# A change to a kernel

A Trainium2 kernel in Tile for eight cores. Each change is traced through the code before it is run; then its result is given, and at the end why.

## The inputs

From the reference program:

~~~python
kernel_name = 'mk_xattn_ffn_d2_seqx_r8_440429'
~~~

The reference program's inputs, by name, type and shape, before any split over the cores:

~~~text
x: bfloat16 [32, 64, 512]
ctx_4096: bfloat16 [32, 64, 512]
L0_xattn_Wq: bfloat16 [64, 64]
L0_xattn_bq: bfloat16 [64]
L0_xattn_Wk: bfloat16 [64, 64]
L0_xattn_bk: bfloat16 [64]
L0_xattn_Wv: bfloat16 [64, 64]
L0_xattn_bv: bfloat16 [64]
L0_xattn_Wo: bfloat16 [64, 64]
L0_xattn_bo: bfloat16 [64]
L0_ffn_W_gate: bfloat16 [512, 8]
L0_ffn_b_gate: bfloat16 [8]
L0_ffn_W_e: bfloat16 [8, 512, 512]
L0_ffn_b_e: bfloat16 [8, 512]
L1_xattn_Wq: bfloat16 [512, 512]
L1_xattn_Wk: bfloat16 [512, 128]
L1_xattn_Wv: bfloat16 [512, 128]
L1_xattn_Wo: bfloat16 [512, 512]
L1_ffn_w_gate: bfloat16 [1376, 512]
L1_ffn_b_gate: bfloat16 [1376]
L1_ffn_w_up: bfloat16 [1376, 512]
L1_ffn_b_up: bfloat16 [1376]
L1_ffn_w_down: bfloat16 [512, 1376]
L1_ffn_b_down: bfloat16 [512]
~~~

## The kernel

This version passes the check below. Parts that the changes do not touch are left out, as marked.

~~~python
import ml_dtypes
import numpy as np
from concourse.replica_groups import get_cc_xor_peer_info
from concourse import mybir
import concourse.bass as bass
ALL = ("core_a", "core_b", "hbm")
GROUPS = [list(range(8))]
def input_shard_spec():
    return {
        "x": (ALL, None, None),
        "ctx_4096": (ALL, None, None),
        "L1_ffn_w_down": (ALL, None),
# ... lines 13 to 29 left out
def kernel(tc, ins, outs):
    nc = tc.nc
    BF = mybir.dt.bfloat16
    F32 = mybir.dt.float32
    U32 = mybir.dt.uint32
    ACTF = mybir.ActivationFunctionType
    OP = mybir.AluOpType
    AX = mybir.AxisListType.X
    V, S, G, T = nc.vector, nc.scalar, nc.gpsimd, nc.tensor
# ... lines 39 to 42 left out
    with ExitStack() as es:
        cp = es.enter_context(tc.tile_pool(name="cp", bufs=1))
        wk = es.enter_context(tc.tile_pool(name="wk", bufs=2))
        psm = es.enter_context(tc.psum_pool(name="psm", bufs=2))
        pp = es.enter_context(tc.psum_pool(name="pp", bufs=1))
        def one(name, dt=F32, tag="A1"):
            pool, tag = (psm, "mm") if tag == "mm" else (pp, tag)
            return pool.tile([128, 512 if dt == F32 else 1024], dt, name=name, tag=tag)
        def two(name, tag):
            return pp.tile([128, 2, 512], F32, name=name, tag=tag)
        C1 = ("A1", "B1")
        C2 = ("A2", "B2")
        brow = cp.tile([128, 512], BF, name="brow")
        browq = cp.tile([128, 256], BF, name="browq")
        browd = cp.tile([128, 512], BF, name="browd")
        V.memset(browq[:], 0.0)
        rows = cp.tile([24, 128], BF, name="rows")
# ... lines 60 to 63 left out
        xb = cp.tile([128, 2, 512], BF, name="xb")
        nc.sync.dma_start(out=xb[:], in_=ins["x"].rearrange("(t b) s l -> (b s) t l", t=2))
        tab = cp.tile([128, 160], BF, name="tab")
# ... lines 67 to 83 left out
        for i, n in enumerate(("v", "o")):
            G.dma_start(
                out=rows[22 + i : 23 + i, :].rearrange("p (a o) -> p a o", a=2),
                in_=ins[f"L0_xattn_b{n}"][None, None, :].to_broadcast([1, 2, 64]),
# ... lines 88 to 90 left out
        rows2 = cp.tile([24, 128], BF, name="rows2")
        gun = cp.tile([128, 11, 128], BF, name="gun")
        dnn = cp.tile([64, 1376], BF, name="dnn")
        wk1 = cp.tile([128, 4, 128], BF, name="wk1")
        wv1 = cp.tile([128, 4, 128], BF, name="wv1")
        we = [cp.tile([128, 4, 512], BF, name=f"we{e}") for e in range(8)]
        wq1 = cp.tile([128, 4, 512], BF, name="wq1")
        wo1 = cp.tile([128, 4, 512], BF, name="wo1")
        def load_we(e):
            nc.sync.dma_start(out=we[e][:], in_=ins["L0_ffn_W_e"][e].rearrange("(c p) h -> p c h", p=128))
        nc.sync.dma_start(out=wk1[:], in_=ins["L1_xattn_Wk"].rearrange("(c p) e -> p c e", p=128))
        nc.sync.dma_start(out=wv1[:], in_=ins["L1_xattn_Wv"].rearrange("(c p) e -> p c e", p=128))
        load_we(0)
        nc.sync.dma_start(out=wg[:], in_=ins["L0_ffn_W_gate"].rearrange("(c p) e -> p c e", p=128))
        nc.sync.dma_start(out=bgt[:], in_=ins["L0_ffn_b_gate"][None, :].to_broadcast([128, 8]))
        nc.sync.dma_start(out=brow[0:8, :], in_=ins["L0_ffn_b_e"][:, :])
        for e in range(1, 4):
            load_we(e)
        for i, n in enumerate(("gate", "up")):
            w = ins[f"L1_ffn_w_{n}"]
            cond = (pid < 4) if i == 0 else (pid >= 4)
            nc.sync.dma_start(out=gun[:, 0:10, :], in_=w[0:1280, :].rearrange("(j p) h -> p j h", p=128), cond=cond)
            nc.sync.dma_start(out=gun[0:96, 10, :], in_=w[1280:1376, :], cond=cond)
        nc.sync.dma_start(out=dnn[:], in_=ins["L1_ffn_w_down"][:, :])
        for e in range(4, 8):
            load_we(e)
        nc.sync.dma_start(out=wq1[:], in_=ins["L1_xattn_Wq"].rearrange("(c p) h -> p c h", p=128))
        nc.sync.dma_start(out=wo1[:], in_=ins["L1_xattn_Wo"].rearrange("(c p) h -> p c h", p=128))
        def W(shape, dt, name, key, bufs=1):
            return wk.tile(shape, dt, name=f"{name}_{key}", tag=f"{name}_{key}", bufs=bufs)
        def ln_stats(src, key):
            st = W([128, 6], F32, "st", key)
            V.bn_stats(st[:], src)
            mv = W([128, 2], F32, "mv", key)
            V.bn_aggr(mv[:], st[:])
            ve = W([128, 1], F32, "ve", key)
            V.tensor_scalar(ve[:], mv[:, 1:2], 1e-5, None, OP.add)
            rs = W([128, 1], F32, "rs", key)
            ins_rs = G.tensor_tensor(rs[:], ve[:], mhalf[:, 0:1], OP.pow)
            return mv, rs, ins_rs.ins
        def ln_apply(src, dt, st, key):
            mv, rs, _ = st
            xn = W([128, 512], dt, "xn", key)
            V.tensor_scalar(xn[:], src, mv[:, 0:1], rs[:], OP.subtract, OP.mult)
            return xn
        def layernorm(src, dt, key):
            return ln_apply(src, dt, ln_stats(src, key), key)
        ident = tab[:, 0:128]
        PTbd = [cp.tile([128, 8, 128], BF, name=f"PTbd{t}") for t in range(2)]
        vaug = [cp.tile([128, 8, 65], BF, name=f"vaug{t}") for t in range(2)]
        mt0 = [cp.tile([128, 128], BF, name=f"mt0{t}") for t in range(2)]
        mt1 = [cp.tile([128, 128], BF, name=f"mt1{t}") for t in range(2)]
        wT = cp.tile([128, 4, 128], BF, name="wT")
        ohe = cp.tile([128, 10, 128], BF, name="ohe")
# ... lines 145 to 150 stand in the diff
        identf = cp.tile([128, 128], F32, name="identf")
        vbd = cp.tile([128, 4, 8, 2, 17], BF, name="vbd")
        cT = cp.tile([128, 4, 256], BF, name="cT")
        Kbd = cp.tile([128, 4, 4, 2, 64], BF, name="Kbd")
        x1 = [cp.tile([128, 512], F32, name=f"x1_{t}") for t in range(2)]
        x2 = [cp.tile([128, 512], F32, name=f"x2_{t}") for t in range(2)]
        x3 = [cp.tile([128, 512], F32, name=f"x3_{t}") for t in range(2)]
        gut = cp.tile([128, 1376], BF, name="gut")
        dnt = cp.tile([128, 11, 64], BF, name="dnt")
        gua = cp.tile([128, 8, 1376], BF, name="gua")
# ... lines 161 to 166 stand in the diff
            pwv = p[:, 0:256].rearrange("p (w o) -> p w o", w=4)
            V.tensor_copy(wT[0:64, lo : lo + 2, 0:64], pwv[0:64, lo : lo + 2])
            V.tensor_copy(wT[64:128, lo : lo + 2, 64:128], pwv[64:128, lo : lo + 2])
        kT = [None, None]
        qT = [None, None]
        nm0 = [None, None]
        def l0_q(t, xn):
            pq = one("pq", F32, "A1")
            for c in range(4):
                T.matmul(pq[:, c * 128 : c * 128 + 128], xn[:, c * 128 : c * 128 + 128], wT[:, 0, :], start=True, stop=False)
                T.matmul(pq[:, c * 128 : c * 128 + 128], ohe[:, 9, :], browq[:, 0:128], start=False, stop=True)
            qT[t] = W([128, 4, 2, 64], BF, "qT", t)
            V.tensor_copy(qT[t][:].rearrange("p c b o -> p (c b o)"), pq[:])
        def l0_k(t):
            pk = one("pk", F32, "mm")
            for c in range(4):
                T.matmul(pk[:, c * 128 : c * 128 + 128], cb[:, t, c * 128 : c * 128 + 128], wT[:, 1, :], start=True, stop=False)
                T.matmul(pk[:, c * 128 : c * 128 + 128], ohe[:, 9, :], browq[:, 128:256], start=False, stop=True)
            kT[t] = W([128, 4, 2, 64], BF, "kT", t)
            S.copy(kT[t][:].rearrange("p c b o -> p (c b o)"), pk[:])
        def l0_v(t):
            pv = one("pv", F32, "mm")
            T.matmul(pv[:], wT[:, 2, :], cb[:, t, :], start=True, stop=True)
            S.activation(vaug[t][:, :, 0:64], pv[:].rearrange("p (h k) -> p h k", h=8), ACTF.Identity, bias=bcol0[:, 0:1])
        def l0_scores(t):
            sc = two("sc", C2[t])
            for hp in range(2):
                r = slice(hp * 64, hp * 64 + 64)
                for c in range(4):
                    for b in range(2):
                        T.matmul(sc[b * 64 : b * 64 + 64, hp, c * 64 : c * 64 + 64], qT[t][r, c, b, :], kT[t][r, c, b, :], start=True, stop=True)
            V.tensor_reduce(
                mt0[t][:].rearrange("p (hp z) -> p hp z", hp=2)[:, :, 0:4],
                sc[:, :, 0:256].rearrange("p hp (c e) -> p hp c e", c=4),
                axis=AX,
                op=OP.max,
            )
        def l0_max(t):
            pm = one("pm", BF, C1[t])
            T.transpose(pm[:, 0:128], mt0[t][:], ident)
            nm0[t] = W([128, 128], BF, "nm", t)
            V.tensor_scalar(nm0[t][:], pm[:, 0:128], -1.0, None, OP.mult)
        def l0_exp(t):
            stp = two("stp", C2[t])
            for hp in range(2):
                r = slice(hp * 64, hp * 64 + 64)
                for c in range(4):
                    for b in range(2):
                        o = stp[b * 64 : b * 64 + 64, hp, c * 64 : c * 64 + 64]
                        T.matmul(o, sel0[r, c, :], nm0[t][r, b * 64 : b * 64 + 64], start=True, stop=False)
                        T.matmul(o, kT[t][r, c, b, :], qT[t][r, c, b, :], start=False, stop=True)
            for b in range(2):
                r = slice(b * 64, b * 64 + 64)
                S.activation(
                    PTbd[t][r, :, b * 64 : b * 64 + 64].rearrange("p (c hp) d -> p hp c d", hp=2),
                    stp[r, :, 0:256].rearrange("p hp (c d) -> p hp c d", c=4),
                    ACTF.Exp,
                    scale=0.125,
                )
        def l0_pv(t):
            oo = two("oo", C2[t])
            for h in range(8):
                T.matmul(oo[:, h // 4, (h % 4) * 65 : (h % 4) * 65 + 65], PTbd[t][:, h, :], vaug[t][:, h, :], start=True, stop=True)
            oov = oo[:, :, 0:260].rearrange("p a (h k) -> p a h k", k=65)
            rc = W([128, 2, 4, 1], F32, "rc", t)
            V.reciprocal(rc[:], oov[:, :, :, 64:65])
            xh = W([128, 512], BF, "xh", t)
            V.tensor_tensor(
                xh[:].rearrange("p (a h k) -> p a h k", a=2, h=4),
                oov[:, :, :, 0:64],
                rc[:].to_broadcast([128, 2, 4, 64]),
                OP.mult,
            )
            return xh
        def l0_out(t, xh):
            py = one("py", F32, C1[t])
            T.matmul(py[:], wT[:, 3, :], xh[:], start=True, stop=True)
            V.scalar_tensor_tensor(x1[t][:], py[:], bcol0[:, 1:2], xb[:, t, :], OP.add, OP.add)
        def kv_ctx(t):
            pc = one("pc", BF, "mm")
            for c in range(4):
                T.transpose(pc[:, c * 128 : c * 128 + 128], cb[:, t, c * 128 : c * 128 + 128], ident)
            S.copy(cT[:, :, t * 128 : t * 128 + 128], pc[:, 0:512].rearrange("p (c k) -> p c k", c=4))
        def kv_k(c2):
            pk1 = one("pk1", F32, "mm")
            for cc_ in range(2):
                c = 2 * c2 + cc_
                for d in range(4):
                    T.matmul(
                        pk1[:, cc_ * 256 : cc_ * 256 + 256],
                        wkr[:, d, 2 * c : 2 * c + 2, :, :].rearrange("p a b e -> p (a b e)"),
                        cT[:, d, :],
                        start=d == 0,
                        stop=d == 3,
                    )
            for j in range(2):
                S.mul(
                    Kbd[:, 2 * c2 : 2 * c2 + 2, :, j, :],
                    pk1[:].rearrange("p (c b k) -> p c b k", c=2, b=4),
                    jm[:, j : j + 1],
                )
        def kv_v():
            pv1 = one("pv1", F32, "mm")
            for b in range(4):
                for half in range(2):
                    for d in range(4):
                        T.matmul(
                            pv1[half * 64 : half * 64 + 64, b * 128 : b * 128 + 128],
                            cT[:, d, b * 64 : b * 64 + 64],
                            wv1[:, d, :],
                            start=d == 0,
                            stop=d == 3,
                        )
# ... lines 280 to 297 stand in the diff
                T.transpose(pd[0:m, j * 64 : j * 64 + 64], dnn[:, j * 128 : j * 128 + m], ident[0:64, 0:64])
            S.copy(dnt[:, 0:10, :], pd[:, 0:640].rearrange("p (j h) -> p j h", j=10))
            S.copy(dnt[0:96, 10, :], pd[0:96, 640:704])
        mk = [None, None]
# ... lines 302 to 308 stand in the diff
            xnT = W([128, 4, 128], BF, "xnTm", t)
            S.copy(xnT[:].rearrange("p c k -> p (c k)"), pt[:])
            xlo = W([128, 4, 128], BF, "xlo", t)
            V.tensor_tensor(xlo[:].rearrange("p c k -> p (c k)"), pt[:], xnT[:].rearrange("p c k -> p (c k)"), OP.subtract)
            xnTm[t] = xnT
            return xlo
        def moe_mask(t, xlo):
            pl = one("pl", F32, C1[t])
            for i, xp in enumerate((xnTm[t], xlo)):
                for c in range(4):
                    T.matmul(pl[:, 0:8], xp[:, c, :], wg[:, c, :], start=i + c == 0, stop=i + c == 4)
            lg = W([128, 8], F32, "lg", t)
            V.tensor_tensor(lg[:], pl[:, 0:8], bgt[:], OP.add)
            mx = W([128, 8], F32, "mx", t)
            V.max(mx[:], lg[:])
            mi = W([128, 8], U32, "mi", t)
            V.max_index(mi[:], mx[:], lg[:])
            mf = W([128, 2], F32, "mf", t)
            V.tensor_copy(mf[:], mi[:, 0:2])
            m0 = W([128, 8], F32, "m0", t)
            V.tensor_scalar(m0[:], jm[:, 2:10], mf[:, 0:1], None, OP.is_equal)
            mk[t] = W([128, 8], F32, "mk", t)
            V.scalar_tensor_tensor(mk[t][:], jm[:, 2:10], mf[:, 1:2], m0[:], OP.is_equal, OP.add)
        def moe_mm(t, e, pre=None):
            pz = psm.tile([128, 512], F32, name="pz", tag="mm")
            T.matmul(pz[:], ohe[:, e, :], brow[:], start=True, stop=False)
            for c in range(4):
# ... lines 336 to 342 stand in the diff
            elif e < 7:
                na = W([128, 512], BF, "na", t, 3)
                V.tensor_tensor(na[:], macc[t][:], r[:], OP.add)
                if e == 6:
                    V.scalar_tensor_tensor(x2[t][:], na[:], 0.5, x1[t][:], OP.mult, OP.add)
# ... lines 348 to 558 stand in the diff
            for arm in tc.SwitchCoreId([mybir.EngineType.Pool, mybir.EngineType.SP], n=512):
                me = arm.logical % 8
# ... lines 561 to 587 stand in the diff
~~~

## The check

Each version is built for the chip and then run in the instruction-level simulator with its race detector on. The run must end, and the outputs must be finite and agree with the reference within bounds. A version can fail by a data race, a semaphore race, a deadlock, NaN or inf, wrong values, a read of memory that it has not written, or a refusal by the build. The simulator fills memory that was never written with NaN and refuses most reads of bytes that still belong to an earlier tile. Tile gives a tile its slot at its first write; tiles of one tag take their slots in the order in which the code first writes them, while other ready work may be reordered; a deadlock over slots is found when the kernel is built.

## Change 1, to the kernel above

~~~diff
--- before.py
+++ after.py
@@ -145,6 +145,7 @@
         sel0 = cp.tile([128, 4, 64], BF, name="sel0")
         bcol0 = cp.tile([128, 2], F32, name="bcol0")
         bcol = cp.tile([128, 24], F32, name="bcol")
+        bhalf = cp.tile([128, 11], F32, name="bhalf")
         jm = cp.tile([128, 10], F32, name="jm")
         wkr = cp.tile([128, 4, 8, 4, 16], BF, name="wkr")
         sel1 = cp.tile([128, 4, 128], BF, name="sel1")
@@ -161,6 +162,7 @@
         dna = cp.tile([128, 8, 704], BF, name="dna")
         ya = cp.tile([128, 2, 7, 512], BF, name="ya")
         zcol = tab[:, 142:143]
+        dnv = dna[:].rearrange("p r (j h) -> p j r h", j=11)
         def w_transpose(p, i):
             T.transpose(p[:, i * 64 : i * 64 + 64], wdup[:, i, :, :].rearrange("p a b -> p (a b)"), ident[0:64, 0:64])
         def w_evict(p, lo):
@@ -280,18 +282,19 @@
             for half in range(2):
                 r = slice(half * 64, half * 64 + 64)
                 S.copy(vbd[r, :, :, half, 0:16], pv1[r, :].rearrange("p (b k d) -> p b k d", b=4, k=8))
-        def ffn_prep():
-            pb2 = one("pb2", BF, "A1")
-            T.transpose(pb2[:, 0:24], rows2[:], ident[0:24, 0:24])
-            V.tensor_copy(bcol[:], pb2[:, 0:24])
-            for k in range(2):
-                pg = one("pg", BF, "A1")
-                for j in range(8 * k, min(11, 8 * k + 8)):
-                    m = 128 if j < 10 else 96
-                    T.transpose(pg[:, (j % 8) * 128 : (j % 8) * 128 + m], gun[0:m, j, :], ident[0:m, 0:m])
-                n = 1024 if k == 0 else 352
-                S.copy(gut[:, 1024 * k : 1024 * k + n], pg[:, 0:n])
-            G.tensor_copy(dnt[:, 10, :], tab[:, 142:143].to_broadcast([128, 64]))
+        def prep_gu(k):
+            if k == 0:
+                pb2 = one("pb2", BF, "A1")
+                T.transpose(pb2[:, 0:24], rows2[:], ident[0:24, 0:24])
+                V.tensor_copy(bcol[:], pb2[:, 0:24])
+                V.tensor_scalar(bhalf[:], bcol[:, 0:11], 0.5, None, OP.mult)
+            pg = one("pg", BF, C1[k])
+            for j in range(8 * k, min(11, 8 * k + 8)):
+                m = 128 if j < 10 else 96
+                T.transpose(pg[:, (j % 8) * 128 : (j % 8) * 128 + m], gun[0:m, j, :], ident[0:m, 0:m])
+            n = 1024 if k == 0 else 352
+            S.copy(gut[:, 1024 * k : 1024 * k + n], pg[:, 0:n])
+        def prep_dn():
             pd = one("pd", BF, "A1")
             for j in range(11):
                 m = 128 if j < 10 else 96
@@ -302,7 +305,7 @@
         xnTm = [None, None]
         macc = [None, None]
         def moe_in(t, st):
-            xn = ln_apply(x1[t][:], F32, st, f"m{t}")
+            xn = ln_apply(x1[t][:], F32, st, "m")
             pt = one("pt", F32, C1[t])
             for c in range(4):
                 T.transpose(pt[:, c * 128 : c * 128 + 128], xn[:, c * 128 : c * 128 + 128], identf[:])
@@ -336,7 +339,7 @@
                 T.matmul(pz[:], xnTm[t][:, c, :], we[e][:, c, :], start=False, stop=c == 3)
             return pz
         def moe_acc(t, e, pz):
-            r = W([128, 512], BF, "r", t, 3)
+            r = W([128, 512], BF, "r", t, 4)
             S.activation(r[:], pz[:], ACTF.Relu, scale=mk[t][:, e : e + 1])
             if e == 0:
                 macc[t] = r
@@ -348,211 +351,153 @@
                 macc[t] = na
             else:
                 V.scalar_tensor_tensor(x2[t][:], r[:], 0.5, x2[t][:], OP.mult, OP.add)
-        ENG = mybir.EngineType
-        with tc.manual_schedule(engines={ENG.PE, ENG.DVE, ENG.Activation}):
-            V.memset(wT[:], 0.0)
-            for t in range(2):
-                V.memset(mt0[t][:], 0.0)
-                V.memset(vaug[t][:, :, 64:65], 1.0)
-            V.memset(PTbd[0][:], 0.0)
-            V.tensor_copy(ohe[:, 9, :], tab[:, 159:160].to_broadcast([128, 128]))
-            sa0 = ln_stats(xb[:, 0, :], "a0")
-            with tc.issue_after(sa0[2]):
-                G.tensor_copy(sel0[:], tab[:, 128:132][:, :, None].to_broadcast([128, 4, 64]))
-            pw = one("pw", BF, "A1")
-            w_transpose(pw, 0)
-            w_transpose(pw, 1)
-            w_evict(pw, 0)
-            S.copy(ohe[:, 0:9, :], tab[:, 150:159][:, :, None].to_broadcast([128, 9, 128]))
-            S.copy(PTbd[1][:].rearrange("p h d -> p (h d)"), zcol.to_broadcast([128, 1024]))
-            xna0 = ln_apply(xb[:, 0, :], BF, sa0, "a0")
-            sa1 = ln_stats(xb[:, 1, :], "a1")
-            with tc.issue_after(sa1[2]):
-                G.tensor_copy(jm[:], tab[:, 140:150])
-                for g in range(4):
-                    G.tensor_copy(wkr[:, :, :, g, :], wk1[:].rearrange("p c (k d) -> p c k d", k=8))
-                G.tensor_copy(vbd[:].rearrange("p b k j d -> p (b k j d)"), zcol.to_broadcast([128, 1088]))
-                G.memset(vbd[0:64, :, :, 0, 16:17], 1.0)
-                G.memset(vbd[64:128, :, :, 1, 16:17], 1.0)
-                G.tensor_copy(identf[:], tab[:, 0:128])
-                G.tensor_copy(rows2[:], tab[0:24, 142:143].to_broadcast([24, 128]))
-                G.tensor_copy(browd[:], zcol.to_broadcast([128, 512]))
-                G.tensor_copy(sel1[:].rearrange("p c (j k) -> p (c j) k", j=2), tab[:, 132:140][:, :, None].to_broadcast([128, 8, 64]))
-                for t in range(2):
-                    G.tensor_copy(mt1[t][:], zcol.to_broadcast([128, 128]))
-            nc.sync.dma_start(out=browd[8:9, :], in_=ins["L1_ffn_b_down"][None, :])
-            for i, n in enumerate(("gate", "up")):
-                src = ins[f"L1_ffn_b_{n}"]
-                nc.sync.dma_start(out=rows2[11 * i : 11 * i + 10, :], in_=src[0:1280].rearrange("(j p) -> j p", p=128))
-                nc.sync.dma_start(out=rows2[11 * i + 10 : 11 * i + 11, 0:96], in_=src[1280:1376][None, :])
-            l0_q(0, xna0)
-            pw2 = one("pw2", BF, "B1")
-            w_transpose(pw2, 2)
-            w_transpose(pw2, 3)
-            l0_k(0)
-            w_evict(pw2, 2)
-            xna1 = ln_apply(xb[:, 1, :], BF, sa1, "a1")
-            pb = one("pb", BF, "B1")
-            T.transpose(pb[:, 0:24], rows[:], ident[0:24, 0:24])
-            V.tensor_copy(bcol0[:], pb[:, 22:24])
-            l0_v(0)
-            l0_scores(0)
-            kv_ctx(0)
-            kv_ctx(1)
-            l0_max(0)
-            l0_exp(0)
-            l0_q(1, xna1)
-            xh0 = l0_pv(0)
-            l0_k(1)
-            l0_out(0, xh0)
-            l0_v(1)
-            sm0 = ln_stats(x1[0][:], "m0")
-            kv_k(0)
-            l0_scores(1)
-            kv_k(1)
-            l0_max(1)
-            xlo0 = moe_in(0, sm0)
-            l0_exp(1)
-            pz0 = moe_mm(0, 0)
-            moe_mask(0, xlo0)
-            xh1 = l0_pv(1)
-            pz1 = moe_mm(0, 1)
-            moe_acc(0, 0, pz0)
-            l0_out(1, xh1)
-            moe_acc(0, 1, pz1)
-            sm1 = ln_stats(x1[1][:], "m1")
-            kv_v()
-        ffn_prep()
-        for e in range(2, 8):
-            moe_acc(0, e, moe_mm(0, e))
-        def moe(t):
-            xlo = moe_in(t, sm1)
-            moe_mask(t, xlo)
-            for e in range(8):
-                moe_acc(t, e, moe_mm(t, e))
-        def attn1(t):
-            xn = layernorm(x2[t][:], BF, f"c{t}")
-            pt = one("pt1", BF, "A1")
+        qT1 = [None, None]
+        nm1 = [None, None]
+        PT1 = [None, None]
+        oo1 = [None, None]
+        def a_in(t, st):
+            xn = ln_apply(x2[t][:], BF, st, f"c{t}")
+            pt = one("pt1", BF, C1[t])
             for c in range(4):
                 T.transpose(pt[:, c * 128 : c * 128 + 128], xn[:, c * 128 : c * 128 + 128], ident)
-            xnT = W([128, 4, 128], BF, "xnTa", t, 1)
+            xnT = W([128, 4, 128], BF, "xnTa", t)
             V.tensor_copy(xnT[:].rearrange("p c k -> p (c k)"), pt[:, 0:512])
-            pq = one("pq1", F32, "A1")
+            return xnT
+        def a_q(t, xnT):
+            pq = one("pq1", F32, C1[t])
             for c in range(4):
                 for d in range(4):
                     T.matmul(pq[:, c * 128 : c * 128 + 128], wq1[:, d, c * 128 : c * 128 + 128], xnT[:, d, :], start=d == 0, stop=d == 3)
-            qT = W([128, 4, 128], BF, "qT1", t, 1)
-            S.copy(qT[:].rearrange("p c k -> p (c k)"), pq[:])
+            qT1[t] = W([128, 4, 128], BF, "qT1", t)
+            S.copy(qT1[t][:].rearrange("p c k -> p (c k)"), pq[:])
+            PT1[t] = W([128, 4, 4, 128], BF, "PT1", "s")
+        def a_scores(t, h2):
+            sc = two("sc1", C2[h2])
+            for rr in range(2):
+                rg = h2 * 2 + rr
+                r = slice(32 * rg, 32 * rg + 32)
+                for c in range(4):
+                    for b in range(2):
+                        T.matmul(
+                            sc[b * 64 : b * 64 + 64, rr, c * 128 : c * 128 + 128],
+                            qT1[t][r, c, b * 64 : b * 64 + 64],
+                            Kbd[r, c, 2 * t + b, :, :].rearrange("p j k -> p (j k)"),
+                            start=True,
+                            stop=True,
+                            tile_position=(32 * rg, b * 64),
+                        )
+            return sc
+        def a_max(t, h2, sc):
             mtv = mt1[t][:].rearrange("p (rg z) -> p rg z", rg=4)
-            for h2 in range(2):
-                sc = two("sc1", C2[h2])
-                for rr in range(2):
-                    rg = h2 * 2 + rr
-                    r = slice(32 * rg, 32 * rg + 32)
-                    for c in range(4):
-                        for b in range(2):
-                            T.matmul(
-                                sc[b * 64 : b * 64 + 64, rr, c * 128 : c * 128 + 128],
-                                qT[r, c, b * 64 : b * 64 + 64],
-                                Kbd[r, c, 2 * t + b, :, :].rearrange("p j k -> p (j k)"),
-                                start=True,
-                                stop=True,
-                                tile_position=(32 * rg, b * 64),
-                            )
-                V.tensor_reduce(mtv[:, 2 * h2 : 2 * h2 + 2, 0:8], sc[:].rearrange("p r (h k) -> p r h k", k=64), axis=AX, op=OP.max)
-            pm = one("pm1", BF, "A1")
+            V.tensor_reduce(mtv[:, 2 * h2 : 2 * h2 + 2, 0:8], sc[:].rearrange("p r (h k) -> p r h k", k=64), axis=AX, op=OP.max)
+        def a_neg(t):
+            pm = one("pm1", BF, C1[t])
             T.transpose(pm[:, 0:128], mt1[t][:], ident)
-            nm = W([128, 128], BF, "nm1", t, 1)
-            V.tensor_scalar(nm[:], pm[:, 0:128], -1.0, None, OP.mult)
-            PT = W([128, 4, 4, 128], BF, "PT1", t, 1)
-            for h2 in range(2):
-                stp = two("st1", C2[h2])
-                for rr in range(2):
-                    rg = h2 * 2 + rr
-                    r = slice(32 * rg, 32 * rg + 32)
-                    for c in range(4):
-                        for b in range(2):
-                            o = stp[:, rr, c * 128 + b * 64 : c * 128 + b * 64 + 64]
-                            T.matmul(o, sel1[r, c, :], nm[r, b * 64 : b * 64 + 64], start=True, stop=False, tile_position=(32 * rg, 0))
-                            T.matmul(
-                                o,
-                                Kbd[r, c, 2 * t + b, :, :].rearrange("p j k -> p (j k)"),
-                                qT[r, c, b * 64 : b * 64 + 64],
-                                start=False,
-                                stop=True,
-                                tile_position=(32 * rg, 0),
-                            )
-                S.activation(PT[:, 2 * h2 : 2 * h2 + 2, :, :].rearrange("p r c q -> p r (c q)"), stp[:], ACTF.Exp, scale=0.25)
+            nm1[t] = W([128, 128], BF, "nm1", t)
+            V.tensor_scalar(nm1[t][:], pm[:, 0:128], -1.0, None, OP.mult)
+        def a_exp(t, h2):
+            stp = two("st1", C2[h2])
+            for rr in range(2):
+                rg = h2 * 2 + rr
+                r = slice(32 * rg, 32 * rg + 32)
+                for c in range(4):
+                    for b in range(2):
+                        o = stp[:, rr, c * 128 + b * 64 : c * 128 + b * 64 + 64]
+                        T.matmul(o, sel1[r, c, :], nm1[t][r, b * 64 : b * 64 + 64], start=True, stop=False, tile_position=(32 * rg, 0))
+                        T.matmul(
+                            o,
+                            Kbd[r, c, 2 * t + b, :, :].rearrange("p j k -> p (j k)"),
+                            qT1[t][r, c, b * 64 : b * 64 + 64],
+                            start=False,
+                            stop=True,
+                            tile_position=(32 * rg, 0),
+                        )
+            S.activation(PT1[t][:, 2 * h2 : 2 * h2 + 2, :, :].rearrange("p r c q -> p r (c q)"), stp[:], ACTF.Exp, scale=0.25)
+        def a_pv(t):
             oo = two("oo1", "A2")
-            for c in range(4):
-                for rg in range(4):
+            for rg in range(4):
+                for c in range(4):
                     for b in range(2):
                         pos = ((c % 2) * 4 + rg) * 34
                         T.matmul(
                             oo[b * 64 : b * 64 + 64, c // 2, pos : pos + 34],
-                            PT[:, rg, c, b * 64 : b * 64 + 64],
+                            PT1[t][:, rg, c, b * 64 : b * 64 + 64],
                             vbd[:, 2 * t + b, 2 * c + rg // 2, :, :].rearrange("p j d -> p (j d)"),
                             start=True,
                             stop=True,
                         )
-            oov = oo[:, :, 0:272].rearrange("p a (h k) -> p a h k", k=17)
-            rc = W([128, 2, 16, 1], F32, "rc1", t, 1)
+            oo1[t] = oo
+        def a_norm(t):
+            oov = oo1[t][:, :, 0:272].rearrange("p a (h k) -> p a h k", k=17)
+            rc = W([128, 2, 16, 1], F32, "rc1", t)
             V.reciprocal(rc[:], oov[:, :, :, 16:17])
-            ao = W([128, 512], BF, "ao", t, 1)
+            ao = W([128, 512], BF, "ao", t)
             V.tensor_tensor(
                 ao[:].rearrange("p (a h k) -> p a h k", a=2, k=16),
                 oov[:, :, :, 0:16],
                 rc[:].to_broadcast([128, 2, 16, 16]),
                 OP.mult,
             )
-            pa = one("pa", BF, "A1")
+            return ao
+        def a_outT(t, ao):
+            pa = one("pa", BF, C1[t])
             for c in range(4):
                 T.transpose(pa[:, c * 128 : c * 128 + 128], ao[:, c * 128 : c * 128 + 128], ident)
-            aoT = W([128, 4, 128], BF, "aoT", t, 1)
+            aoT = W([128, 4, 128], BF, "aoT", t)
             V.tensor_copy(aoT[:].rearrange("p c k -> p (c k)"), pa[:, 0:512])
-            py = one("py1", F32, "A1")
+            return aoT
+        def a_out(t, aoT):
+            py = one("py1", F32, C1[t])
             for c in range(4):
                 T.matmul(py[:], aoT[:, c, :], wo1[:, c, :], start=c == 0, stop=c == 3)
             V.tensor_tensor(x3[t][:], py[:], x2[t][:], OP.add)
         hT = [cp.tile([128, 11, 128], BF, name=f"hT{t}") for t in range(2)]
         yo = [cp.tile([128, 512], BF, name=f"yo{t}") for t in range(2)]
-        def ffn(t):
-            xn = layernorm(x3[t][:], BF, f"f{t}")
+        fT = [None, None]
+        def f_in(t, st):
+            xn = ln_apply(x3[t][:], BF, st, f"f{t}")
             pt = one("pt2", BF, "mm")
             for c in range(4):
                 T.transpose(pt[:, c * 128 : c * 128 + 128], xn[:, c * 128 : c * 128 + 128], ident)
-            fT = W([128, 4, 128], BF, "fT", t, 1)
-            V.tensor_copy(fT[:].rearrange("p c k -> p (c k)"), pt[:, 0:512])
-            po = one("po", F32, ("B1", "A1")[t])
-            for j0 in range(0, 11, 2):
-                js = range(j0, min(11, j0 + 2))
-                pz = psm.tile([128, 4, 128], F32, name="pzf", tag="mm")
-                sg = W([128, 2, 128], BF, "sg", t, 3)
-                for j in js:
-                    m = 128 if j < 10 else 96
-                    k = j - j0
-                    for i in range(2):
-                        for c in range(4):
-                            T.matmul(
-                                pz[0:m, 2 * k + i, :],
-                                gua[:, 4 * i + c, 128 * j : 128 * j + m],
-                                fT[:, c, :],
-                                start=c == 0,
-                                stop=c == 3,
-                            )
-                for j in js:
-                    m = 128 if j < 10 else 96
-                    k = j - j0
-                    S.activation(sg[0:m, k, :], pz[0:m, 2 * k, :], ACTF.Silu, bias=bcol[0:m, j : j + 1])
-                    V.scalar_tensor_tensor(hT[t][0:m, j, :], pz[0:m, 2 * k + 1, :], bcol[0:m, 11 + j : 12 + j], sg[0:m, k, :], OP.add, OP.mult)
-                for j in js:
-                    m = 128 if j < 10 else 96
-                    T.matmul(po[:], hT[t][0:m, j, :], dnv[0:m, j, :, :], start=j == 0, stop=False)
-            T.matmul(po[:], ohe[:, 8, :], browd[:], start=False, stop=True)
-            V.tensor_tensor(yo[t][:], po[:], x3[t][:], OP.add)
+            fT[t] = W([128, 4, 128], BF, "fT", t)
+            V.tensor_copy(fT[t][:].rearrange("p c k -> p (c k)"), pt[:, 0:512])
+        def rows_of(j):
+            return 128 if j < 10 else 96
+        def f_gu(t, j0, pz):
+            for k, j in enumerate(range(j0, min(11, j0 + 2))):
+                m = rows_of(j)
+                for i in range(2):
+                    for c in range(4):
+                        T.matmul(pz[0:m, 2 * k + i, :], gua[:, 4 * i + c, 128 * j : 128 * j + m], fT[t][:, c, :], start=c == 0, stop=c == 3)
+        def f_act_tanh(t, j0, pz):
+            n = min(11, j0 + 2) - j0
+            m = rows_of(j0 + n - 1)
+            th = W([128, 2, 128], F32, "th", t, 2)
+            zh = W([128, 2, 128], BF, "zh", t, 2)
+            for k in range(n):
+                j = j0 + k
+                S.activation(th[0:m, k, :], pz[0:m, 2 * k, :], ACTF.Tanh, bias=bhalf[0:m, j : j + 1], scale=0.5)
+                S.activation(zh[0:m, k, :], pz[0:m, 2 * k, :], ACTF.Identity, bias=bhalf[0:m, j : j + 1], scale=0.5)
+            sg = W([128, 2, 128], BF, "sg", t, 3)
+            V.scalar_tensor_tensor(sg[0:m, 0:n, :], th[0:m, 0:n, :], 1.0, zh[0:m, 0:n, :], OP.add, OP.mult)
+            for k in range(n):
+                j = j0 + k
+                V.scalar_tensor_tensor(hT[t][0:m, j, :], pz[0:m, 2 * k + 1, :], bcol[0:m, 11 + j : 12 + j], sg[0:m, k, :], OP.add, OP.mult)
+        def f_act_silu(t, j0, pz):
+            sg = W([128, 2, 128], BF, "sg", t, 3)
+            for k, j in enumerate(range(j0, min(11, j0 + 2))):
+                m = rows_of(j)
+                S.activation(sg[0:m, k, :], pz[0:m, 2 * k, :], ACTF.Silu, bias=bcol[0:m, j : j + 1])
+                V.scalar_tensor_tensor(hT[t][0:m, j, :], pz[0:m, 2 * k + 1, :], bcol[0:m, 11 + j : 12 + j], sg[0:m, k, :], OP.add, OP.mult)
+        def f_bias(po, cols):
+            T.matmul(po, ohe[:, 8, :], browd[:, cols], start=True, stop=False)
+        def f_down(t, j0, po, hs):
+            for j in range(j0, min(11, j0 + 2)):
+                m = rows_of(j)
+                T.matmul(po, hT[t][0:m, j, :], dnv[0:m, j, hs, :], start=False, stop=j == 10)
         ov = out.rearrange("(r t b) s l -> (b s) t r l", r=8, t=2)
-        def gather(t):
-            sem = cc.sems[2 + t]
+        def gather(t, cols, sem):
+            nc.scalar.dma_start(out=ov[:, t, 0, cols], in_=yo[t][:, cols])
             n = 0
             for r in range(1, 8):
                 n += bin(get_cc_xor_peer_info(r, r).peer_dma_mask).count("1")
@@ -561,27 +506,202 @@
                 if me:
                     p = get_cc_xor_peer_info(arm.logical, me, node_id_4=arm.node_id_4)
                     cc.remote_dma(
-                        ya[:, t, me - 1, :],
-                        yo[t][:],
+                        ya[:, t, me - 1, cols],
+                        yo[t][:, cols],
                         remote_sem=sem,
                         pid=p.peer_pid,
                         routing_id=p.peer_routing_id,
                         dma_engine_mask=p.peer_dma_mask,
                     )
                 else:
-                    cc.wait_inc(sem, n, acquire=[ya[:, t, :, :]])
-                    nc.sync.dma_start(out=ov[:, t, 1:8, :], in_=ya[:, t, :, :])
-            nc.sync.dma_start(out=ov[:, t, 0, :], in_=yo[t][:])
-        cc = es.enter_context(tc.collective(replica_groups=GROUPS, shared_outs=[gua[:], dna[:], ya[:]], sems=4))
+                    cc.wait_inc(sem, n, acquire=[ya[:, t, :, cols]])
+                    nc.sync.dma_start(out=ov[:, t, 1:8, cols], in_=ya[:, t, :, cols])
+        ENG = mybir.EngineType
+        es.enter_context(tc.manual_schedule(engines={ENG.PE, ENG.DVE, ENG.Activation}))
+        V.memset(wT[:], 0.0)
+        for t in range(2):
+            V.memset(mt0[t][:], 0.0)
+            V.memset(vaug[t][:, :, 64:65], 1.0)
+        V.memset(PTbd[0][:], 0.0)
+        V.tensor_copy(ohe[:, 9, :], tab[:, 159:160].to_broadcast([128, 128]))
+        sa0 = ln_stats(xb[:, 0, :], "a0")
+        with tc.issue_after(sa0[2]):
+            G.tensor_copy(sel0[:], tab[:, 128:132][:, :, None].to_broadcast([128, 4, 64]))
+        pw = one("pw", BF, "A1")
+        w_transpose(pw, 0)
+        w_transpose(pw, 1)
+        w_evict(pw, 0)
+        S.copy(ohe[:, 0:9, :], tab[:, 150:159][:, :, None].to_broadcast([128, 9, 128]))
+        S.copy(PTbd[1][:].rearrange("p h d -> p (h d)"), zcol.to_broadcast([128, 1024]))
+        xna0 = ln_apply(xb[:, 0, :], BF, sa0, "a0")
+        sa1 = ln_stats(xb[:, 1, :], "a1")
+        with tc.issue_after(sa1[2]):
+            G.tensor_copy(jm[:], tab[:, 140:150])
+            for g in range(4):
+                G.tensor_copy(wkr[:, :, :, g, :], wk1[:].rearrange("p c (k d) -> p c k d", k=8))
+            G.tensor_copy(vbd[:].rearrange("p b k j d -> p (b k j d)"), zcol.to_broadcast([128, 1088]))
+            G.memset(vbd[0:64, :, :, 0, 16:17], 1.0)
+            G.memset(vbd[64:128, :, :, 1, 16:17], 1.0)
+            G.tensor_copy(identf[:], tab[:, 0:128])
+            G.tensor_copy(rows2[:], tab[0:24, 142:143].to_broadcast([24, 128]))
+            G.tensor_copy(browd[:], zcol.to_broadcast([128, 512]))
+            G.tensor_copy(sel1[:].rearrange("p c (j k) -> p (c j) k", j=2), tab[:, 132:140][:, :, None].to_broadcast([128, 8, 64]))
+            for t in range(2):
+                G.tensor_copy(mt1[t][:], zcol.to_broadcast([128, 128]))
+        nc.sync.dma_start(out=browd[8:9, :], in_=ins["L1_ffn_b_down"][None, :])
+        for i, n in enumerate(("gate", "up")):
+            src = ins[f"L1_ffn_b_{n}"]
+            nc.sync.dma_start(out=rows2[11 * i : 11 * i + 10, :], in_=src[0:1280].rearrange("(j p) -> j p", p=128))
+            nc.sync.dma_start(out=rows2[11 * i + 10 : 11 * i + 11, 0:96], in_=src[1280:1376][None, :])
+        l0_q(0, xna0)
+        pw2 = one("pw2", BF, "B1")
+        w_transpose(pw2, 2)
+        w_transpose(pw2, 3)
+        l0_k(0)
+        w_evict(pw2, 2)
+        xna1 = ln_apply(xb[:, 1, :], BF, sa1, "a1")
+        pb = one("pb", BF, "B1")
+        T.transpose(pb[:, 0:24], rows[:], ident[0:24, 0:24])
+        V.tensor_copy(bcol0[:], pb[:, 22:24])
+        l0_v(0)
+        l0_scores(0)
+        kv_ctx(0)
+        kv_ctx(1)
+        l0_max(0)
+        l0_exp(0)
+        l0_q(1, xna1)
+        xh0 = l0_pv(0)
+        l0_k(1)
+        l0_out(0, xh0)
+        l0_v(1)
+        sm0 = ln_stats(x1[0][:], "m0")
+        kv_k(0)
+        l0_scores(1)
+        kv_k(1)
+        l0_max(1)
+        xlo0 = moe_in(0, sm0)
+        l0_exp(1)
+        pz0 = moe_mm(0, 0)
+        moe_mask(0, xlo0)
+        xh1 = l0_pv(1)
+        pz1 = moe_mm(0, 1)
+        moe_acc(0, 0, pz0)
+        l0_out(1, xh1)
+        moe_acc(0, 1, pz1)
+        sm1 = ln_stats(x1[1][:], "m1")
+        kv_v()
+        pz2 = moe_mm(0, 2)
+        pz3 = moe_mm(0, 3)
+        moe_acc(0, 2, pz2)
+        prep_gu(0)
+        pz = moe_mm(0, 4)
+        moe_acc(0, 3, pz3)
+        prep_gu(1)
+        pz5 = moe_mm(0, 5)
+        moe_acc(0, 4, pz)
+        prep_dn()
+        cc = es.enter_context(tc.collective(replica_groups=GROUPS, shared_outs=[gua[:], dna[:], ya[:]], sems=5))
         i0 = cc.remote_dma_broadcast_einops(gua[:], gut[:], remote_sem=cc.sems[0], repeat="R p f -> S p R f")
         i1 = cc.remote_dma_broadcast_einops(dna[:], dnt[:].rearrange("p a b -> p (a b)"), remote_sem=cc.sems[1], repeat="R p f -> S p R f")
         cc.wait_inc(cc.sems[0], i0, acquire=[gua[:]])
         cc.wait_inc(cc.sems[1], i1, acquire=[dna[:]])
-        dnv = dna[:].rearrange("p r (j h) -> p j r h", j=11)
-        attn1(0)
-        moe(1)
-        attn1(1)
-        ffn(0)
-        gather(0)
-        ffn(1)
-        gather(1)
+        xlo1 = moe_in(1, sm1)
+        pz6 = moe_mm(0, 6)
+        moe_acc(0, 5, pz5)
+        moe_mask(1, xlo1)
+        pz7 = moe_mm(0, 7)
+        moe_acc(0, 6, pz6)
+        pz0 = moe_mm(1, 0)
+        moe_acc(0, 7, pz7)
+        sc0 = ln_stats(x2[0][:], "c0")
+        pz1 = moe_mm(1, 1)
+        moe_acc(1, 0, pz0)
+        pz2 = moe_mm(1, 2)
+        moe_acc(1, 1, pz1)
+        xa0 = a_in(0, sc0)
+        pz3 = moe_mm(1, 3)
+        moe_acc(1, 2, pz2)
+        a_q(0, xa0)
+        pz4 = moe_mm(1, 4)
+        moe_acc(1, 3, pz3)
+        s0 = a_scores(0, 0)
+        s1 = a_scores(0, 1)
+        a_max(0, 0, s0)
+        pz5 = moe_mm(1, 5)
+        moe_acc(1, 4, pz4)
+        a_max(0, 1, s1)
+        pz6 = moe_mm(1, 6)
+        moe_acc(1, 5, pz5)
+        a_neg(0)
+        pz7 = moe_mm(1, 7)
+        moe_acc(1, 6, pz6)
+        a_exp(0, 0)
+        moe_acc(1, 7, pz7)
+        a_exp(0, 1)
+        sc1 = ln_stats(x2[1][:], "c1")
+        a_pv(0)
+        xa1 = a_in(1, sc1)
+        ao0 = a_norm(0)
+        aT0 = a_outT(0, ao0)
+        a_q(1, xa1)
+        a_out(0, aT0)
+        s0 = a_scores(1, 0)
+        s1 = a_scores(1, 1)
+        a_max(1, 0, s0)
+        sf0 = ln_stats(x3[0][:], "f0")
+        a_max(1, 1, s1)
+        f_in(0, sf0)
+        po0 = one("po", F32, "A1")
+        f_bias(po0[:], slice(0, 512))
+        def gu0(j0):
+            pz = psm.tile([128, 4, 128], F32, name="pzf", tag="mm")
+            f_gu(0, j0, pz)
+            f_act_tanh(0, j0, pz)
+        def dn0(j0):
+            f_down(0, j0, po0[:], slice(0, 8))
+        a_neg(1)
+        gu0(0)
+        a_exp(1, 0)
+        a_exp(1, 1)
+        gu0(2)
+        dn0(0)
+        gu0(4)
+        dn0(2)
+        a_pv(1)
+        ao1 = a_norm(1)
+        gu0(6)
+        aT1 = a_outT(1, ao1)
+        dn0(4)
+        a_out(1, aT1)
+        sf1 = ln_stats(x3[1][:], "f1")
+        gu0(8)
+        dn0(6)
+        gu0(10)
+        dn0(8)
+        f_in(1, sf1)
+        dn0(10)
+        V.tensor_tensor(yo[0][:], po0[:], x3[0][:], OP.add)
+        gather(0, slice(0, 512), cc.sems[2])
+        poa = one("poa", F32, "B1")
+        pob = one("pob", F32, "A1")
+        f_bias(poa[:, 0:256], slice(0, 256))
+        pza = two("pza", "A2")
+        pzb = two("pzb", "B2")
+        pzs = [psm.tile([128, 4, 128], F32, name="pzf", tag="mm") for _ in range(2)]
+        pzs += [p[:, i, :].rearrange("p (a b) -> p a b", a=4) for p in (pza, pzb) for i in range(2)]
+        for i, pz in enumerate(pzs):
+            f_gu(1, 2 * i, pz)
+            f_act_silu(1, 2 * i, pz)
+            if i >= 2:
+                f_down(1, 2 * i - 4, poa[:, 0:256], slice(0, 4))
+        f_down(1, 8, poa[:, 0:256], slice(0, 4))
+        f_bias(pob[:, 0:256], slice(256, 512))
+        for i in range(3):
+            f_down(1, 2 * i, pob[:, 0:256], slice(4, 8))
+        f_down(1, 10, poa[:, 0:256], slice(0, 4))
+        V.tensor_tensor(yo[1][:, 0:256], poa[:, 0:256], x3[1][:, 0:256], OP.add)
+        gather(1, slice(0, 256), cc.sems[3])
+        for i in range(3, 6):
+            f_down(1, 2 * i, pob[:, 0:256], slice(4, 8))
+        V.tensor_tensor(yo[1][:, 256:512], pob[:, 0:256], x3[1][:, 256:512], OP.add)
+        gather(1, slice(256, 512), cc.sems[4])
~~~

### Trace

1. Hunks in order.
 - Hunk 1 adds `bhalf` [128,11] F32.
 - Hunk 2 moves `dnv`, a view of `dna`, up.
 - Hunk 3 splits `ffn_prep` into `prep_gu(k)` (`pb2` A1, `pg` on `C1[k]`) and `prep_dn` (`pd` A1). It adds a `bhalf` write and drops `G.tensor_copy(dnt[:, 10, :], ...)`.
 - Hunk 4 gives the moe `xn` the key "m" for both t.
 - Hunk 5 gives `r` 4 buffers.
 - Hunk 6 extends the manual order of PE, DVE and Activation to the end. It splits `attn1` and `ffn` into pieces, adds `th`/`zh`, shares `PT1` under key "s", and interleaves the calls.
 - Hunk 7 makes `gather` take columns and a semaphore, and the collective has 5 semaphores.

2. Slots of `mm` (two banks) under fixed order. The writes go `pz0`, `pz1`, `pv1`, `pz2`, `pz3`, then (0,4), (0,5).
 - (0,4) needs the slot of `pz2`, and `moe_acc(0, 2, pz2)` stands before it.
 - (0,5) needs `pz3`, and `moe_acc(0, 3, pz3)` stands before it.
 - (0,6) follows acc 4, (0,7) follows acc 5, (1,0) follows acc 6, (1,1) follows acc 7.
 - (1,7) follows `moe_acc(1, 5, pz5)`.
 - Afterwards come `pt2` of t=0, six `pzf`, `pt2` of t=1, and two more `pzf`. Each `gu0` issues its readers at once.
 No cycle arises on `mm`.

3. Slots of A1 and B1, one bank each.
 - A1: `pb2`, `pg`(0), `pd`, `pt1`(0), `pq1`(0), `pm1`(0), `pa`(0), `py1`(0), `po0`, `pob`. The readers of each are written before the next tile's first write.
 - `po0` stays open from `f_bias(po0[:], ...)` to the add into `yo[0]`. In between, t=1 uses B1 only: `pm1`, `pa`, `py1`.
 - The first write of `pob`, `f_bias(pob[:, 0:256], ...)`, comes after the `yo[0]` add in program order.
 - B1: `pg`(1), `pt`(1), `pl`(1), `pt1`(1), `pq1`(1), `pm1`(1), `pa`(1), `py1`(1), `poa`. These are ordered the same way.

4. Slots of A2 and B2, two banks each.
 - A2: `sc1`(0,0) is reduced by `a_max(0, 0, s0)` before `a_exp(0, 0)`, whose Exp precedes `a_pv(0)`.
 - `a_norm(0)` precedes `a_scores(1, 0)`, `a_max(1, 0, s0)` precedes `a_exp(1, 0)`, and `ao1 = a_norm(1)` precedes `pza`.
 - B2: `s1`, `st1`, `s1`, `st1`, `pzb` run with the readers between.
 The slot question ends without a deadlock.

5. Is `PT1` safe with one shared slot? `a_q(1, xa1)` creates the second tile, but its first write is the Exp in `a_exp(1, 0)`. The last read of the first is in `a_pv(0)`, earlier in PE order, so Activation waits on finished work. `xn_m` is similar: `moe_in(1, sm1)` writes it after the transposes of `moe_in(0, sm0)`. The `r` ring of 4 has its DVE readers shortly behind each write.

6. Accumulation flags. The page on PSUM in the Trainium skill says a starting matmul clears the bits of its whole bank.
 - `f_bias` starts `po0`, `poa` and `pob`, each alone in its bank, and `f_down` uses `start=False`.
 - `poa` receives j0 = 0, 2, 4, 6 at i = 2..5, then 8, then 10. `pob` receives 0, 2, 4 and then 6, 8, 10. Each block is added once, with `stop=j == 10` last.
 - In `f_gu`, each 128-column group finishes before the next start in that bank. The clear leaves data alone.

7. Values and operands of the tanh form. SiLU(z) = (z/2)(1 + tanh(z/2)). With scale 0.5 and `bhalf` = half the bias, `th` = tanh(z/2), `zh` = z/2, and `(th + 1) * zh` agrees.
 - For j0 = 0, n = 2 and m = 128. For j0 = 8, m = 128. For j0 = 10, n = 1 and m = 96, and only `th[0:96, 0:1]` is read.
 - `bhalf` is written from `bcol[:, 0:11]` in `prep_gu(0)`, long before use.
 - The last DVE operation reads one PSUM tensor, with `sg` and `bcol` in SBUF, which is allowed.

8. The column split. `slice(0, 4)` of r with h = 64 gives 256 columns, and `slice(4, 8)` gives 256..511, matching `browd[:, cols]`. Each gather waits on its own semaphore 2, 3 or 4 of five, and acquires only its own `ya` columns. `n` sums the same seven mask counts. The own-row output moves to the scalar queue and reads the same columns of `yo`. No shared counter is found.

9. The removed fill. Who writes `dnt[96:128, 10, :]` now? `prep_dn` writes `S.copy(dnt[:, 0:10, :], ...)` over all 128 partitions, and `S.copy(dnt[0:96, 10, :], pd[0:96, 640:704])` over 96. `dnt` is allocated after every omitted line range, and all code after the allocation stands in the listing or the diff. No other line writes it. `dnt` is in `cp` with one buffer, so 32 partitions × 64 bf16 elements are never written.

10. Are those bytes read? `cc.remote_dma_broadcast_einops(dna[:], dnt[:].rearrange("p a b -> p (a b)"), ...)` sends all 128 partitions × 704 columns, and columns 640..703 on partitions 96..127 belong to the hole. The DMA therefore reads NaN fill on every core and places it in `dna[96:128, r, 640:704]`. Downstream, `f_down` takes `dnv[0:m, j, hs, :]` with m = 96 for j = 10, so the matmuls do not consume it and the outputs stay finite. The breach is the source read itself, which the check names: a read of memory the version has not written.

11. Does `gut` have the same hole? Block 10 transposes `gun[0:96, 10, :]` to `pg[:, 256:352]`, 128 partitions wide, and `n = 352` copies exactly the written columns. `gut` is full.

12. Space: `r` adds 2 KiB. The shared `xn` and `PT1` save 2 and 4 KiB. `th`, `zh` and `bhalf` add about 3 KiB. The total shrinks.

13. Weighing. Slots, flags, values and semaphores all close. One fault stands on every schedule: the broadcast of `dnt` reads 32 partitions of block 10 that lost their only writer. The remaining doubt is whether a transfer of unread fill is flagged, since no compute consumes it. The forecast is a failure by a read of unwritten memory at that broadcast.

Verdict before the run: it reads memory that it has not written, or goes out of bounds (chance of passing: 27 in 100).

### Result

The version read memory that it had not written, or went out of bounds.

~~~text
concourse.bass_interp.WorkerFailure: Worker process crashed during simulation: 1 (exit code 1), 2 (exit code 1), 4 (exit code 1), 5 (exit code 1), 6 (exit code 1), 7 (exit code 1)
Worker 1 raised RuntimeError: Attempt to read data for sbuf tensor dnt_199 (id: 61) accessed memory that's partially uninitialized
(The other workers' errors are in this exception's `raised`, and on stderr.)
~~~

## Trying a fix

Steps 9 and 10 found this fault: the message's `dnt_199` is `dnt`, whose block 10 lacks partitions 96 to 127 when the broadcast reads it. The dropped `G.tensor_copy` must return before the 96-row copy; `prep_dn` keeps fill and copy together. Step 11 clears `gut`.

~~~diff
--- before.py
+++ after.py
@@ -296,4 +296,5 @@
             S.copy(gut[:, 1024 * k : 1024 * k + n], pg[:, 0:n])
         def prep_dn():
+            G.tensor_copy(dnt[:, 10, :], tab[:, 142:143].to_broadcast([128, 64]))
             pd = one("pd", BF, "A1")
             for j in range(11):
~~~

The fill writes all 128 partitions of block 10, the later `S.copy` overwrites 0 to 95, and the broadcast waits for both. The fill depends only on `tab`, so Activation's added wait on Pool closes no cycle; no space or semaphore count changes. The crash came before the split gathers and the tanh form ended, so a hidden race or value fault stays possible, but the trace closes both. A pass is likely. Chance of passing: 88 in 100.

The patched version passed the check.

The run confirms that with the fill back no core reads unwritten bytes and that slots, races and values pass; the patched version was not run on a chip. The patch cures the fault and gives up only the removal of the fill, so the narrow `S.copy` again waits for Pool. The fill could also stand beside the other Pool fills under `tc.issue_after(sa1[2])`. No hunk was tested alone.

## Why change 1 failed

The deciding rule comes from the check: a version can fail by a read of memory that it has not written, and the source read of a `repeat=` broadcast fails so whether or not any compute uses the bytes. A broadcast with `repeat=` is a push, so each core reads its own `dnt` as the source. Before the change, the dropped fill protected the same broadcast.

On a chip only stale bytes would travel, and no output takes them; only the checker objects.

The trace in hindsight. The forecast before the change was right. Step 9 decided it by listing the remaining writers of `dnt`, and step 10 followed the hole into the broadcast. The result settles step 13's doubt whether a transfer of fill that no compute consumes is flagged: it is. One clause of step 10 is false: the simulator refuses the read of `dnt`, so the refused read places no NaN fill in `dna`. The printed message also lists only six of the eight workers and gives only worker 1's error.

Step 1 misplaces some lines: the extended `manual_schedule` and the interleaved calls stand in the seventh hunk, not the sixth, and the new signature `def gather(t, cols, sem):` stands in the sixth; nothing depends on this. Step 3's lists are not full: B1 omits the earlier `pw2` and `pb` and the `pm` and `py` of t=1, and A1 likewise omits `pw` and others. These are also ordered, so nothing changes. The recounts of step 10 (columns 640 to 703), step 11 (352 columns) and step 12 (2 KiB for `r`, 2 and 4 KiB saved) hold. The patched version's pass showed no second fault.

To carry over. When a preparation function is split or moved, list every remaining writer of a tile that is sent whole and compare their partitions and columns with the transfer's source, padding included, even if no later matmul reads the padding.
